# A change to a kernel

A Trainium2 kernel in raw Bass. Each change is traced through the code before it is run; then its result is given, and at the end why.

## The inputs

From the reference program:

~~~python
kernel_name = 'mk_rec_standalone_d1_rec_r8_1b6151'
~~~

The reference program's inputs, by name, type and shape:

~~~text
r_user_dense: float32 [1024, 25]
r_user_id: int32 [1024]
r_item_id: int32 [1024]
r_item_category: int32 [1024]
r_item_dur_bkt: int32 [1024]
r_item_dense: float32 [1024, 3]
r_history_seq: int32 [1024, 200]
L0_rec_user_W: float32 [25000, 64]
L0_rec_item_W: float32 [62500, 64]
L0_rec_cat_W: float32 [1000, 16]
L0_rec_dur_W: float32 [20, 8]
L0_rec_hist_W: float32 [62501, 64]
L0_rec_aW0: float32 [256, 64]
L0_rec_ab0: float32 [64]
L0_rec_aW1: float32 [64, 32]
L0_rec_ab1: float32 [32]
L0_rec_aW2: float32 [32, 1]
L0_rec_ab2: float32 [1]
L0_rec_mW0: float32 [244, 256]
L0_rec_mb0: float32 [256]
L0_rec_mW1: float32 [256, 128]
L0_rec_mb1: float32 [128]
L0_rec_mW2: float32 [128, 1]
L0_rec_mb2: float32 [1]
~~~

## The kernel

This version passes the check below. Parts that the changes do not touch are left out, as marked.

~~~python
from contextlib import ExitStack
import concourse.bass as bass
from concourse import mybir
ACT = mybir.ActivationFunctionType
ALU = mybir.AluOpType
AX = mybir.AxisListType
F32 = mybir.dt.float32
I32 = mybir.dt.int32
U32 = mybir.dt.uint32
def build_recommender(
    nc, user_dense, user_id, item_id, item_category, item_dur_bkt, item_dense, history_seq,
    user_W, item_W, cat_W, dur_W, hist_W, aW0, ab0, aW1, ab1, aW2, ab2,
    mW0, mb0, mW1, mb1, mW2, mb2, out,
):
    P = 128
    BATCH, HISTORY = history_seq.shape
    TILES = BATCH // P
    D = hist_W.shape[1]
    LAST = hist_W.shape[0] - 1
    LAST_KEY = float(-LAST)
    A0, A1 = aW0.shape[1], aW1.shape[1]
    UNIT = 8
    SLOTS = 2
    HALF = UNIT // 2
    N = HALF * P
    BLOCK = SLOTS * UNIT
    BLOCKS = -(-HISTORY // BLOCK)
    COLS = BLOCKS * BLOCK
    HEAD = 4
    LEAST = (HEAD - 1) * BLOCK
    REST_GROUP = 3
    REST_GROUPS = -(-(BLOCKS - HEAD) // REST_GROUP)
    REST_START = HEAD * BLOCK
    C_DIM, DUR_DIM = cat_W.shape[1], dur_W.shape[1]
    UD, ID = user_dense.shape[1], item_dense.shape[1]
    X_UD = 2 * D
    X_ID = X_UD + UD
    X_POOL = X_ID + ID
    X_DIM = X_POOL + D
    X_IDS = X_DIM
    M0, M1 = mW0.shape[1], mW1.shape[1]
    X_HI = X_DIM - P
    CD_AT = -(-X_HI // 32) * 32
    CD = C_DIM + DUR_DIM
    X_K = CD_AT + CD
    LAG = 2
    CAT_CHUNKS = -(-cat_W.shape[0] // P)
    CHUNKS = CAT_CHUNKS + 1
    MASKED = -1000000000.0
    def per_row(ap):
        if len(ap.shape) == 1:
            return ap.rearrange("(p t) -> p t", t=TILES)
        return ap.rearrange("(p t) n -> p t n", t=TILES)
    ctx = ExitStack()
    with ctx:
        def sb(name, shape, dt=F32):
            return ctx.enter_context(nc.sbuf_tensor(name, shape, dt))
        def bank(name):
            return ctx.enter_context(nc.psum_tensor(name, [P, N], F32))
        def sem(name):
            return ctx.enter_context(nc.semaphore(name))
        def slot_sems(name):
            return [sem(f"{name}_{s}") for s in range(SLOTS)]
# ... lines 64 to 93 left out
        wa = sb("wa", [D, A0])
        wb = sb("wb", [D, A0])
        wd = sb("wd", [D, A0])
        w0 = sb("w0", [2 * D, A0])
        w_item = sb("w_item", [D, 2 * A0])
        b0 = sb("b0", [2 * A0, 1])
        w1 = sb("w1", [2 * A0, 2 * A1])
        b1 = sb("b1", [2 * A1, 1])
        w2 = sb("w2", [2 * A1, 2])
        b2 = sb("b2", [P, 1])
        mw0_lo = sb("mw0_lo", [P, M0])
        mw0_hi = sb("mw0_hi", [X_K, M0])
# ... lines 106 to 108 left out
        mbias1 = sb("mbias1", [M1, 1])
        mbias2 = sb("mbias2", [P, 1])
        last_row = sb("last_row", [P, D])
        item_term = sb("item_term", [2 * A0, TILES * P])
        feat = sb("feat", [P, 2, SLOTS, UNIT, 2 * D])
        featT = sb("featT", [2 * D, SLOTS, 2 * N])
        h0 = sb("h0", [2 * A0, SLOTS, N])
        h1 = sb("h1", [2 * A1, SLOTS, N])
        SCORE_COLS = 2 * COLS + UNIT
        scores = sb("scores", [P, SCORE_COLS])
# ... lines 119 to 134 left out
        x_rows = sb("x_rows", [P, TILES, D + UD + ID])
# ... lines 136 to 145 left out
        m1 = sb("m1", [M1, P])
        neg_mbias2 = sb("neg_mbias2", [P, 1])
        z_slots = sb("z_slots", [P, TILES + LAG])
        z = z_slots[:, LAG:]
# ... lines 150 to 166 left out
        history_loaded = sem("history_loaded")
        attention_weights_loaded = sem("attention_weights_loaded")
        mlp_loaded = sem("mlp_loaded")
        weights_cleared = sem("weights_cleared")
        identity_step = sem("identity_step")
        mlp_cleared = sem("mlp_cleared")
# ... lines 173 to 181 left out
        pick_step = sem("pick_step")
        features_picked = sem("features_picked")
        items_landed = sem("items_landed")
        users_landed = sem("users_landed")
        fold_step = sem("fold_step")
        cleared = sem("cleared")
# ... lines 188 to 224 left out
        sort_step = sem("sort_step")
        dve_passed = sem("dve_passed")
        block_sorted = sem("block_sorted")
        pool_step = sem("pool_step")
# ... lines 229 to 233 left out
        history_pooled = sem("history_pooled")
        x_taken = sem("x_taken")
        diagonals_ready = sem("diagonals_ready")
        x_transposed = sem("x_transposed")
        xT_copied = sem("xT_copied")
        one_hot_ready = sem("one_hot_ready")
        cd_summed = sem("cd_summed")
        cd_copied = sem("cd_copied")
        last_x_transposed = sem("last_x_transposed")
        last_xT_copied = sem("last_xT_copied")
        m0_summed = sem("m0_summed")
        m0_ready = sem("m0_ready")
        m1_summed = sem("m1_summed")
        m1_ready = sem("m1_ready")
        m2_summed = sem("m2_summed")
        z_ready = sem("z_ready")
        sigmoid_step = sem("sigmoid_step")
        exp_z = sem("exp_z")
        unsort_step = sem("unsort_step")
        out_stored = sem("out_stored")
        block = ctx.enter_context(nc.Block())
        def blocks_of(columns):
            return (columns + (BLOCK - 1)) >> 4
        block_registers = {}
        def block_at(eng, group, n):
            eng.reg_mov(block_registers[eng], eng.snap(group * REST_GROUP + n + HEAD))
            return eng.snap(block_registers[eng], min_val=HEAD, max_val=BLOCKS - 1)
        def item_of(t):
            return x_slots[:, bass.ds(t + LAG, 1), 0:D]
        def columns_of(eng, t):
            return eng.value_load(needed[0:1, bass.ds(t, 1)], min_val=0, max_val=HISTORY)
        def own_columns_of(eng, t):
            return eng.value_load(own_most[0:1, bass.ds(t, 1)], min_val=0, max_val=HISTORY)
        MLP_LOADS = 16 * (12 + M0 // P)
        ATTENTION_LOADS = 16 * 14
        @block.sync
        def _(sp):
            sp.dma_start(ids[:, 1, :], per_row(user_id)).then_inc(user_ids_loaded, 16)
            sp.dma_start(history[:, :, :], per_row(history_seq)).then_inc(history_loaded, 16)
            sp.wait_ge(mlp_cleared, 1)
            full = cat_W.shape[0] // P
            for dst, src in (
                (cd_rows[:, 0:full, 0:C_DIM], cat_W[0:full * P, :].rearrange("(c p) n -> p c n", p=P)),
                (cd_rows[0:cat_W.shape[0] - full * P, full, 0:C_DIM], cat_W[full * P:, :]),
                (cd_rows[0:dur_W.shape[0], CAT_CHUNKS, C_DIM:CD], dur_W),
                (mw0_lo[:, :], mW0[0:P, :]), (mw0_hi[0:X_HI, :], mW0[P + CD:, :]), (mw0_hi[CD_AT:X_K, :], mW0[P:P + CD, :]),
                (mw1[:, :, :], mW1.rearrange("(c p) n -> p c n", p=P)), (mw2[:, :], mW2),
                *((mbias0[:, m:m + 1], mb0[m * P:(m + 1) * P].rearrange("(p a) -> p a", a=1)) for m in range(M0 // P)),
                (mbias1[:, :], mb1.rearrange("(p a) -> p a", a=1)),
                (mbias2[:, :], mb2.rearrange("(p a) -> p a", a=1).broadcast_to([P, 1])),
                (x_rows[:, :, D:D + UD], per_row(user_dense)),
                (x_rows[:, :, D + UD:], per_row(item_dense)),
            ):
                sp.dma_start(dst, src).then_inc(mlp_loaded, 16)
            base = sp.alloc_register("sp_blocks")
            sp.reg_mov(base, 1)
            blocks_now = sp.alloc_register("sp_blocks_now")
            landed_count = [[sp.alloc_register(f"sp_landed_{b}_{s}") for s in range(SLOTS)] for b in range(2)]
            filled_count = [sp.alloc_register(f"sp_filled_{s}") for s in range(SLOTS)]
            for register in (*landed_count[0], *landed_count[1], *filled_count):
                sp.reg_mov(register, 0)
            sp.wait_ge(attention_weights_loaded, ATTENTION_LOADS)
            sp.wait_ge(needed_ready, 1)
            def gathered(b, s, columns):
                sp.reg_add(landed_count[b][s], landed_count[b][s], 16 * columns)
            def pass_on(b, s):
                sp.wait_ge(landed[b][s], landed_count[b][s])
                sp.sem_inc(rows_ready[s], 1)
            def pass_on_block(b):
                for s in range(SLOTS):
                    gathered(b, s, UNIT)
                    pass_on(b, s)
            def fill(g, s, start):
                sp.wait_ge(hist_kept[s], g)
                sp.wait_ge(transposed_hi[s], g)
                sp.sem_inc(sp_passed, 1)
                sp.dma_start(feat[:, (HEAD - 1) & 1, s, start:UNIT, 0:D],
                             last_row[:, :].unsqueeze(1).broadcast_to([P, UNIT - start, D])).then_inc(filled[s], 16)
                sp.reg_add(filled_count[s], filled_count[s], 16)
                sp.wait_ge(filled[s], filled_count[s])
                sp.sem_inc(sp_passed, 1)
            with sp.Fori(0, TILES) as t:
                columns = own_columns_of(sp, t)
# ... lines 317 to 348 left out
        def _(pool):
            nc.gpsimd.memset(w1[:, :], 0.0).then_inc(weights_cleared, 1)
            nc.gpsimd.memset(w2[:, :], 0.0).then_inc(weights_cleared, 1)
            nc.gpsimd.memset(identity[:, :], 0.0).then_inc(identity_step, 1)
            pool.wait_ge(identity_step, 1)
# ... lines 354 to 361 left out
            for t in range(TILES):
                pool.indirect_dma_start(
                    x_rows[:, t, 0:D], None, user_W,
                    bass.IndirectOffsetOnAxis(ap=ids_clamped[:, 1, t:t + 1], axis=0),
                ).then_inc(users_landed, 16)
            nc.gpsimd.memset(keys_sorted[:, :, :], LAST_KEY).then_inc(cleared, 1)
            pool.wait_ge(ids_step, 2)
# ... lines 369 to 373 left out
            def buffers_free(s, count):
                pool.wait_ge(hist_kept[s], count)
                pool.wait_ge(transposed_hi[s], count)
                pool.sem_inc(pool_passed, 1)
            def gather(b, s, columns, index):
                for k in columns:
                    pool.indirect_dma_start(
                        feat[:, b, s, k, 0:D], None, hist_W,
                        bass.IndirectOffsetOnAxis(ap=index[:, s * UNIT + k:s * UNIT + k + 1], axis=0),
                    ).then_inc(landed[b][s], 16)
# ... lines 384 to 400 left out
                        gather(v & 1, s, range(UNIT), index_head[:, v, :])
                pool.reg_mov(after_odd, 1)
                def gather_columns(start):
                    s, k = divmod(start, UNIT)
                    if k == 0:
                        buffers_free(s, before + (HEAD - 1))
                    gather((HEAD - 1) & 1, s, [k], index_head[:, HEAD - 1, :])
                    if start < BLOCK - 1:
                        with pool.If(columns > LEAST + start + 1):
                            gather_columns(start + 1)
                with pool.If(columns > LEAST):
                    pool.reg_mov(blocks_now, HEAD)
                    pool.reg_mov(after_odd, 0)
                    pool.wait_ge(index_ready[HEAD - 1], t + 1)
                    gather_columns(0)
                    with pool.If(columns > REST_START):
                        with pool.Fori(HEAD, BLOCKS) as v:
                            with pool.If(columns > v * BLOCK):
                                pool.reg_add(rest_count, rest_count, 1)
                                pool.wait_ge(rest_index_ready, rest_count)
                                for s in range(SLOTS):
                                    buffers_free(s, before + v + 1)
                                    gather(0, s, range(UNIT), index_rest)
                        pool.reg_mov(blocks_now, pool.snap(blocks_of(columns)))
                        pool.reg_mov(after_odd, 1)
                pool.reg_add(base, base, blocks_now)
            pool.wait_ge(weights_ready, 1)
            two = slice(BLOCK, 3 * BLOCK)
            nc.gpsimd.tensor_tensor(weighted_two, hist[:, (TILES - 1) & 1, two, :],
                                    own_exp[:, two].unsqueeze(2).broadcast_to([P, 2 * BLOCK, D]), ALU.mult).then_inc(weighted_ready, 1)
        @block.scalar
        def _(act):
            for n, table_ids in ((0, item_id), (2, item_category), (3, item_dur_bkt)):
                act.dma_start(ids[:, n, :], per_row(table_ids)).then_inc(ids_loaded, 16)
            for counted in (*hist_kept, *copied_lo, *copied_hi, *relu0_done, *relu1_done, *scored,
                            x_taken, xT_copied, m0_ready, m1_ready, z_ready):
                act.sem_inc(counted, 1)
            for counted in hist_kept:
                act.sem_inc(counted, 1)
            loads = [
                (wa[:, :], aW0[0:D, :]), (wb[:, :], aW0[D:2 * D, :]), (w0[D:2 * D, :], aW0[2 * D:3 * D, :]),
                (wd[:, :], aW0[3 * D:4 * D, :]),
                (b2[:, :], ab2.rearrange("(p a) -> p a", a=1).broadcast_to([P, 1])),
                (last_row[:, :], hist_W[LAST:LAST + 1, :].broadcast_to([P, D])),
            ]
            for h in range(2):
                loads += [(b0[h * A0:(h + 1) * A0, :], ab0.rearrange("(p a) -> p a", a=1)),
                          (b1[h * A1:(h + 1) * A1, :], ab1.rearrange("(p a) -> p a", a=1))]
            for h in range(2):
                loads += [(w1[h * A0:(h + 1) * A0, h * A1:(h + 1) * A1], aW1),
                          (w2[h * A1:(h + 1) * A1, h:h + 1], aW2)]
            assert 16 * len(loads) == ATTENTION_LOADS
            for n, (dst, src) in enumerate(loads):
                if n == len(loads) - 4:
                    act.wait_ge(weights_cleared, 2)
                act.dma_start(dst, src).then_inc(attention_weights_loaded, 16)
            act.wait_ge(keys_step, 5)
            for t in range(TILES):
                last = nc.scalar.activation(signs[:, t, :], wrapped[:, t, :], ACT.Sign, scale=-1.0, bias=sign_bias[:, :],
                                            accum_out=sign_sums[:, t:t + 1])
            last.then_inc(signs_summed, 1)
            act.wait_ge(attention_weights_loaded, ATTENTION_LOADS)
            act.wait_ge(mlp_loaded, MLP_LOADS)
            nc.scalar.activation(neg_mbias2[:, :], mbias2[:, :], ACT.Copy, scale=-1.0).then_inc(sigmoid_step, 1)
            act.wait_ge(items_transposed, 2)
            nc.scalar.activation(itemT[:, N:2 * N], p_hi[0:D, :], ACT.Copy).then_inc(itemT_copied, 1)
            for c in range(2):
                act.wait_ge(item_term_summed, c + 1)
                nc.scalar.activation(item_term[:, c * N:(c + 1) * N], p_h0[c][:, :], ACT.Identity,
                                     bias=b0[:, :]).then_inc(item_term_ready, 1)
            act.wait_ge(last_transposed, 2)
            nc.scalar.activation(featT[:, 1, N:2 * N], p_hi[:, :], ACT.Copy).then_inc(last_copied_hi, 1)
            act.wait_ge(last_added, 2)
            nc.scalar.activation(h0[:, 1, :], h0[:, 1, :], ACT.Relu).then_inc(last_relu0, 1)
            act.wait_ge(last_l1, 1)
            nc.scalar.activation(h1[:, 1, :], p_h1[0:2 * A1, :], ACT.Relu, bias=b1[:, :]).then_inc(last_relu1, 1)
            act.wait_ge(users_landed, 16 * TILES)
            act.wait_ge(items_landed, 16 * TILES)
            act.wait_ge(needed_ready, 1)
            block_registers[act] = act.alloc_register("act_block")
            base = act.alloc_register("act_blocks")
            act.reg_mov(base, 1)
            late_at = act.alloc_register("act_late_scores")
            act.reg_mov(late_at, 2 * COLS)
            def relu1(s, g):
                act.wait_ge(layer2_done[s], g)
                act.wait_ge(layer1_done[s], g + 1)
                nc.scalar.activation(h1[:, s, :], p_h1[0:2 * A1, :], ACT.Relu, bias=b1[:, :]).then_inc(relu1_done[s], 1)
            def put_scores(s, g, at):
                act.wait_ge(layer2_done[s], g + 1)
                nc.scalar.activation(scores[:, bass.ds(at, UNIT)], p_score[:, s * UNIT:(s + 1) * UNIT], ACT.Identity,
                                     bias=b2[:, :]).then_inc(scored[s], 1)
            def exponentials(t):
                act.wait_ge(max_ready, t + 1)
                nc.scalar.activation(expd[:, :], tile_scores[:, :], ACT.Exp,
                                     bias=neg_max[:, :], accum_out=exp_sum[:, :]).then_inc(exp_ready, 1)
            def act_unit(t, v, g, s, b, between=lambda: None):
                act.wait_ge(rows_ready[s], g)
                nc.scalar.activation(
                    hist[:, bass.ds(t & 1, 1), bass.ds(v * BLOCK + s * UNIT, UNIT), :].rearrange("p a c d -> p (a c) d"),
                    feat[:, b, s, :, 0:D], ACT.Copy).then_inc(hist_kept[s], 1)
                act.wait_ge(transposed_lo[s], g + 1)
                nc.scalar.activation(featT[:, s, 0:N], p_lo[:, :], ACT.Copy).then_inc(copied_lo[s], 1)
                act.wait_ge(transposed_hi[s], g + 2)
                nc.scalar.activation(featT[:, s, N:2 * N], p_hi[:, :], ACT.Copy).then_inc(copied_hi[s], 1)
                relu1(1 - s, g)
                between()
                act.wait_ge(item_added[s], g + 1)
                nc.scalar.activation(h0[:, s, :], h0[:, s, :], ACT.Relu).then_inc(relu0_done[s], 1)
                if s == 0:
                    put_scores(1, g, act.snap(late_at, min_val=0, max_val=SCORE_COLS - UNIT))
                else:
                    put_scores(0, g, (t & 1) * COLS + v * BLOCK)
                    act.reg_mov(late_at, act.snap((t & 1) * COLS + v * BLOCK + UNIT))
            def take_x(t):
                if isinstance(t, int) and t == TILES:
                    act.wait_ge(history_pooled, t + 1)
                act.wait_ge(x_transposed, t + 1)
                nc.scalar.activation(x_now[:, D:2 * D].unsqueeze(1), x_slots[:, bass.ds(t, 1), 0:D], ACT.Copy)
                if isinstance(t, int) and t > TILES:
                    nc.scalar.activation(x_now[:, X_DIM:], x_slots[:, t, 2 * D:], ACT.Copy).then_inc(x_taken, 1)
                else:
                    nc.scalar.activation(x_now[:, X_POOL:].unsqueeze(1), x_slots[:, bass.ds(t, 1), D:], ACT.Copy).then_inc(x_taken, 1)
                act.wait_ge(x_taken, t + 2)
                act.sem_inc(act_passed, 1)
                for n in range(2):
                    ins = nc.scalar.activation(ids_diagonal[:, n, :], identity[:, :], ACT.Copy,
                                               scale=x_now[:, X_IDS + n:X_IDS + n + 1])
                ins.then_inc(diagonals_ready, 1)
            def copy_xT(t):
                act.wait_ge(m0_summed, t + 1)
                act.wait_ge(x_transposed, t + 2)
                if isinstance(t, int) and t > TILES:
                    act.wait_ge(one_hot_ready, t + 2)
                last = nc.scalar.activation(xT_lo[:, :], p_xT[0], ACT.Copy)
                if not (isinstance(t, int) and t > TILES):
                    last = nc.scalar.activation(xT_hi[0:X_HI, :], p_xT[1][0:X_HI, :], ACT.Copy)
                last.then_inc(xT_copied, 1)
            def copy_cd(t):
                act.wait_ge(cd_summed, t + 2)
                nc.scalar.activation(xT_hi[CD_AT:X_K, :], p_cd, ACT.Copy).then_inc(cd_copied, 1)
            def copy_last_xT():
                act.wait_ge(last_x_transposed, 1)
                nc.scalar.activation(xT_hi[0:X_HI, :], p_xT[1][0:X_HI, :], ACT.Copy).then_inc(last_xT_copied, 1)
            def relu_m0(t):
                act.wait_ge(m1_summed, t + 1)
                act.wait_ge(m0_summed, t + 2)
                for m in range(M0 // P):
                    ins = nc.scalar.activation(m0[:, m, :], p_m0[:, m * P:(m + 1) * P], ACT.Relu, bias=mbias0[:, m:m + 1])
                ins.then_inc(m0_ready, 1)
            def relu_m1(t):
                act.wait_ge(m2_summed, t + 1)
                act.wait_ge(m1_summed, t + 2)
                nc.scalar.activation(m1[:, :], p_m1, ACT.Relu, bias=mbias1[:, :]).then_inc(m1_ready, 1)
            def put_z(t):
                act.wait_ge(m2_summed, t + 2)
                nc.scalar.activation(z_slots[:, bass.ds(t, 1)], p_z, ACT.Copy).then_inc(z_ready, 1)
            mlp_steps = {(0, 0): take_x, (0, 1): copy_xT, (1, 0): copy_cd, (1, 1): relu_m0, (2, 0): relu_m1, (2, 1): put_z}
            with act.Fori(0, TILES) as t:
                columns = columns_of(act, t + 1)
                before = act.snap(base, min_val=1, max_val=TILES * BLOCKS + 1)
                act.wait_ge(history_pooled, t + 1)
                act.sem_inc(act_passed, 1)
                act.wait_ge(scores_reset, t + 1)
                act.sem_inc(act_passed, 1)
                for v in range(HEAD - 1):
                    for s in range(SLOTS):
# ... lines 568 to 595 left out
            put_z(TILES + 1)
            act.wait_ge(sigmoid_step, 1)
            act.wait_ge(z_ready, TILES + LAG + 1)
            nc.scalar.activation(z, z, ACT.Exp, scale=-1.0, bias=neg_mbias2[:, :]).then_inc(exp_z, 1)
        @block.tensor
        def _(pe):
            for counted in (*transposed_lo, *transposed_hi, *layer0_done, *layer1_done, *layer2_done,
                            x_transposed, cd_summed, m0_summed, m1_summed, m2_summed):
                pe.sem_inc(counted, 1)
            for counted in transposed_hi:
                pe.sem_inc(counted, 1)
            pe.wait_ge(identity_step, 2)
            pe.wait_ge(order_step, 8)
# ... lines 609 to 612 left out
            pe.wait_ge(items_landed, 16 * TILES)
            for c, dst in enumerate((p_lo, p_hi)):
                for k in range(HALF):
                    last = nc.tensor.transpose(dst[0:D, k * P:(k + 1) * P], x[:, c * HALF + k, 0:D], identity[:, :])
                last.then_inc(items_transposed, 1)
            pe.wait_ge(fold_step, 3)
# ... lines 619 to 622 left out
            pe.wait_ge(last_feat, 2)
            for c, dst in enumerate((p_lo, p_hi)):
                for k in range(HALF):
                    last = nc.tensor.transpose(dst[:, k * P:(k + 1) * P], last_unit[:, c * HALF + k, :], identity[:, :])
                last.then_inc(last_transposed, 1)
            pe.wait_ge(last_copied_lo, 1)
            pe.wait_ge(item_term_ready, 2)
            nc.tensor.matmul(p_h0[1][0:A0, :], w0[:, :], featT[:, 1, 0:N], start=True, stop=True)
            pe.wait_ge(last_copied_hi, 1)
            nc.tensor.matmul(p_h0[1][A0:2 * A0, :], w0[:, :], featT[:, 1, N:2 * N],
                             start=True, stop=True).then_inc(last_l0, 1)
            pe.wait_ge(last_relu0, 1)
            nc.tensor.matmul(p_h1[0:2 * A1, :], w1[:, :], h0[:, 1, :], start=True, stop=True).then_inc(last_l1, 1)
            pe.wait_ge(last_relu1, 1)
            for k in range(HALF):
                last = nc.tensor.matmul(p_score[:, k:UNIT:HALF], h1[:, 1, k * P:(k + 1) * P], w2[:, :],
                                        start=True, stop=True)
            last.then_inc(last_l2, 1)
            pe.wait_ge(last_scored, 1)
            pe.wait_ge(mlp_loaded, MLP_LOADS)
            pe.wait_ge(needed_ready, 1)
            block_registers[pe] = pe.alloc_register("pe_block")
            base = pe.alloc_register("pe_blocks")
            pe.reg_mov(base, 1)
            def layer1(s, g):
                pe.wait_ge(relu1_done[1 - s], g if s == 1 else g + 1)
                pe.wait_ge(relu0_done[s], g if s == 1 else g + 1)
                nc.tensor.matmul(p_h1[0:2 * A1, :], w1[:, :], h0[:, s, :], start=True, stop=True).then_inc(layer1_done[s], 1)
            def layer2(s, g):
                pe.wait_ge(scored[s], g)
                pe.wait_ge(relu1_done[s], g + 1)
                for k in range(HALF):
                    last = nc.tensor.matmul(p_score[:, s * UNIT + k:(s + 1) * UNIT:HALF],
                                            h1[:, s, k * P:(k + 1) * P], w2[:, :], start=True, stop=True)
                last.then_inc(layer2_done[s], 1)
# ... lines 658 to 675 left out
            def transpose_x(t):
                pe.wait_ge(one_hot_ready, t + 1)
                pe.wait_ge(xT_copied, t + 1)
                pe.wait_ge(features_picked, t + 1)
                pe.wait_ge(diagonals_ready, t + 1)
                nc.tensor.transpose(p_xT[0], x_now[:, 0:P], identity[:, :])
                if not (isinstance(t, int) and t > TILES):
                    nc.tensor.transpose(p_xT[1][0:X_HI, :], x_now[:, P:X_DIM], identity[:, :])
                for n in range(2):
                    last = nc.tensor.matmul(p_ids[:, n * P:(n + 1) * P], ones[:, :], ids_diagonal[:, n, :],
                                            start=True, stop=True)
                last.then_inc(x_transposed, 1)
            def sum_cd(t):
                pe.wait_ge(z_ready, t + 1)
                pe.wait_ge(one_hot_ready, t + 2)
                for c in range(CHUNKS):
                    last = nc.tensor.matmul(p_cd, cd_rows[:, c, :], one_hot[:, c, :], start=(c == 0), stop=(c == CHUNKS - 1))
                last.then_inc(cd_summed, 1)
            def transpose_last_x():
                pe.wait_ge(xT_copied, TILES + LAG + 1)
                pe.wait_ge(history_pooled, TILES + LAG)
                nc.tensor.transpose(p_xT[1][0:X_HI, :], x_now[:, P:X_DIM], identity[:, :]).then_inc(last_x_transposed, 1)
                pe.wait_ge(last_xT_copied, 1)
            def sum_m0(t):
                pe.wait_ge(m0_ready, t + 1)
                pe.wait_ge(xT_copied, t + 2)
                pe.wait_ge(cd_copied, t + 1)
                for m in range(M0 // P):
                    nc.tensor.matmul(p_m0[:, m * P:(m + 1) * P], mw0_lo[:, m * P:(m + 1) * P], xT_lo[:, :],
                                     start=True, stop=False)
                    last = nc.tensor.matmul(p_m0[:, m * P:(m + 1) * P], mw0_hi[:, m * P:(m + 1) * P], xT_hi[:, :],
                                            start=False, stop=True)
                last.then_inc(m0_summed, 1)
            def sum_m1(t):
                pe.wait_ge(m1_ready, t + 1)
                pe.wait_ge(m0_ready, t + 2)
                for m in range(M0 // P):
                    last = nc.tensor.matmul(p_m1, mw1[:, m, :], m0[:, m, :], start=(m == 0), stop=(m == M0 // P - 1))
                last.then_inc(m1_summed, 1)
            def sum_m2(t):
                pe.wait_ge(m1_ready, t + 2)
                nc.tensor.matmul(p_z, m1[:, :], mw2[:, :], start=True, stop=True).then_inc(m2_summed, 1)
# ... lines 718 to 750 left out
        def _(dve):
# ... lines 752 to 755 left out
            dve.sem_inc(pool_step, 3)
            nc.vector.memset(sign_bias[:, :], LAST - 0.5).then_inc(cleared, 1)
            for never_written, value in ((ones, 1.0), (masked, MASKED), (own_exp, 0.0), (pooled, 0.0), (scores, 0.0),
                                         (xT_hi, 0.0)):
# ... lines 760 to 804 left out
            nc.vector.tensor_tensor(beats[:, :, :], rank_by[:, :].unsqueeze(1).broadcast_to(by_row),
                                    rank_by[:, :].unsqueeze(2).broadcast_to(by_row), ALU.is_gt).then_inc(order_step, 1)
            dve.wait_ge(order_step, 4)
            nc.vector.tensor_reduce(rank[:, :], beats[:, :, :], op=ALU.add, axis=AX.X).then_inc(order_step, 1)
            dve.wait_ge(order_step, 5)
            dve.wait_ge(cleared, 9)
            nc.vector.tensor_tensor(row_of[:, LAG:LAG + TILES, :], rank[:, :].unsqueeze(1).broadcast_to(by_row),
                                    numbers[:, 1, :].unsqueeze(2).broadcast_to(by_row), ALU.is_equal).then_inc(order_step, 1)
            dve.wait_ge(order_step, 6)
            tile_rows = row_of[:, LAG:LAG + TILES, :]
# ... lines 815 to 827 left out
            def pick_keys(t):
                return nc.vector.tensor_tensor(picked, keys[:, :, :],
                                               row_of[:, bass.ds(t + LAG, 1), :].rearrange("p a r -> p (a r)").unsqueeze(2)
                                               .broadcast_to([P, TILES, HISTORY]), ALU.mult)
            def sum_keys(destination):
                return nc.vector.tensor_reduce(destination, picked.rearrange("p r c -> p c r"), op=ALU.add, axis=AX.X)
            def load_keys():
                return nc.vector.tensor_copy(unsorted[:, :], keys_next[:, :])
            def pick_features(t, picks):
                dve.wait_ge(x_transposed, t + 1)
                dve.wait_ge(pick_step, picks)
                dve.sem_inc(dve_passed, 1)
                products = picked_flat[:, 0:TILES * (D + UD + ID)].rearrange("p (r c) -> p r c", r=TILES)
                nc.vector.tensor_tensor(products, x_rows[:, :, :],
                                        row_of[:, bass.ds(t, 1), :].rearrange("p a r -> p (a r)").unsqueeze(2)
                                        .broadcast_to([P, TILES, D + UD + ID]), ALU.mult).then_inc(pick_step, 1)
                dve.wait_ge(pick_step, picks + 1)
                for destination, source in ((x_now[:, 0:D], products[:, :, 0:D]), (x_now[:, X_UD:X_POOL], products[:, :, D:])):
                    last = nc.vector.tensor_reduce(destination, source.rearrange("p r c -> p c r"), op=ALU.add, axis=AX.X)
                last.then_inc(features_picked, 1)
                dve.wait_ge(features_picked, t + 1)
                dve.sem_inc(pick_step, 1)
            found = top[:, :, :].rearrange("p s c -> p (s c)")
            def sort_block(t, v, sorted_before):
                dve.wait_ge(block_sorted, sorted_before)
                for s in range(SLOTS):
                    dve.wait_ge(sort_step, sorted_before * 4 + 2 * s)
                    dve.sem_inc(dve_passed, 1)
                    nc.vector.max(out=top[:, s, :], in_=unsorted[:, :]).then_inc(sort_step, 1)
                    dve.wait_ge(sort_step, sorted_before * 4 + 2 * s + 1)
                    dve.sem_inc(dve_passed, 1)
                    nc.vector.match_replace(out=unsorted[:, :], in_to_replace=top[:, s, :], in_values=unsorted[:, :],
                                            imm_value=LAST_KEY).then_inc(sort_step, 1)
                nc.vector.tensor_copy(keys_sorted[:, bass.ds(t + 1, 1), bass.ds(v * BLOCK, BLOCK)], found.unsqueeze(1))
            def index_block(destination):
                nc.vector.tensor_scalar(destination, found, -1.0, 0.0, ALU.mult, ALU.max).then_inc(block_sorted, 1)
            def index_head_block(v, sorted_before):
                index_block(index_head[:, v, :])
                dve.wait_ge(block_sorted, sorted_before + 1)
                dve.sem_inc(index_ready[v], 1)
            def index_rest_block(t, v):
                index_block(index_rest_sorted[:, bass.ds(t & 1, 1), bass.ds((v - HEAD) * BLOCK, BLOCK)]
                            .rearrange("p a c -> p (a c)"))
            def pool_block(t, v, pooled_before):
# ... lines 872 to 874 left out
                nc.vector.tensor_tensor(
                    weighted[:, :, :], hist[:, bass.ds(t & 1, 1), columns, :].rearrange("p a c d -> p (a c) d"),
                    own_exp[:, columns].unsqueeze(2).broadcast_to([P, BLOCK, D]), ALU.mult).then_inc(pool_step, 1)
                dve.wait_ge(pool_step, pooled_before * 3 + 1)
                nc.vector.tensor_reduce(part[:, :], weighted[:, :, :].rearrange("p c d -> p d c"), op=ALU.add,
# ... lines 880 to 882 left out
                dve.wait_ge(pool_step, pooled_before * 3 + 3)
                dve.sem_inc(dve_passed, 1)
            pick_keys(0).then_inc(keys_step, 1)
            dve.wait_ge(keys_step, 7)
# ... lines 887 to 900 left out
            dve.wait_ge(counts_step, 4)
            dve.wait_ge(attention_weights_loaded, ATTENTION_LOADS)
            nc.vector.tensor_tensor(w0[0:D, :], wa[:, :], wd[:, :], ALU.add).then_inc(fold_step, 1)
            for h in range(2):
                nc.vector.tensor_tensor(w_item[:, h * A0:(h + 1) * A0], wb[:, :], wd[:, :],
                                        ALU.subtract).then_inc(fold_step, 1)
            dve.wait_ge(items_transposed, 1)
            nc.vector.tensor_copy(itemT[:, 0:N], p_lo[0:D, :]).then_inc(itemT_copied, 1)
            last_rows = last_row[:, :].unsqueeze(1).broadcast_to([P, TILES, D])
            nc.vector.tensor_copy(last_unit[:, :, 0:D], last_rows).then_inc(last_feat, 1)
            dve.wait_ge(items_landed, 16 * TILES)
# ... lines 912 to 919 left out
            for h in range(2):
                part_rows = slice(h * A0, (h + 1) * A0)
                nc.vector.tensor_tensor(h0[part_rows, 1, :], p_h0[1][part_rows, :], item_term[part_rows, h * N:(h + 1) * N],
                                        ALU.add).then_inc(last_added, 1)
# ... lines 924 to 935 left out
            dve.wait_ge(last_l2, 1)
            nc.vector.tensor_scalar(last_score[:, :], p_score[:, 0:TILES], b2[:, :], None, ALU.add).then_inc(last_scored, 1)
            dve.wait_ge(last_scored, 1)
            block_registers[dve] = dve.alloc_register("dve_block")
# ... lines 940 to 945 left out
            TILE_STEPS = 8
            TILE_PICKS = 4
            def softmax(t, steps_before):
# ... lines 949 to 951 left out
                dve.wait_ge(tile_step, steps_before + 3)
                dve.sem_inc(dve_passed, 1)
                nc.vector.copy_predicated(tile_scores[:, :], padding[:, :], masked[:, :]).then_inc(tile_step, 1)
                dve.wait_ge(tile_step, steps_before + 4)
                nc.vector.tensor_reduce(neg_max[:, :], tile_scores[:, :], op=ALU.max, axis=AX.X, negate=True).then_inc(max_ready, 1)
                dve.wait_ge(exp_ready, t + 1)
                nc.vector.reciprocal(inv_sum[:, :], exp_sum[:, :]).then_inc(tile_step, 1)
                nc.vector.scalar_tensor_tensor(out=last_exp[:, :].unsqueeze(1), in0=tile_keys, scalar=LAST_KEY,
                                               in1=expd[:, :].unsqueeze(1), op0=ALU.is_le, op1=ALU.mult,
                                               accum_out=last_exp_sum[:, :]).then_inc(tile_step, 1)
                dve.wait_ge(tile_step, steps_before + 6)
                nc.vector.tensor_tensor(own_exp[:, 0:HISTORY], expd[:, :], last_exp[:, :], ALU.subtract).then_inc(tile_step, 1)
                nc.vector.tensor_scalar(pooled[:, :], last_row[:, :], last_exp_sum[:, :], None, ALU.mult).then_inc(tile_step, 1)
                dve.wait_ge(tile_step, steps_before + 8)
                dve.sem_inc(dve_passed, 1)
            def finish_pooling(t):
                nc.vector.tensor_scalar(x_slots[:, bass.ds(t, 1), D:2 * D], pooled[:, :].unsqueeze(1),
                                        inv_sum[:, :], None, ALU.mult).then_inc(history_pooled, 1)
            def dve_unit(t, g, s, b, between):
                dve.wait_ge(rows_ready[s], g)
                nc.vector.tensor_tensor(feat[:, b, s, :, D:2 * D], feat[:, b, s, :, 0:D],
                                        item_of(t).broadcast_to([P, UNIT, D]), ALU.mult).then_inc(product_ready[s], 1)
                between()
                dve.wait_ge(layer1_done[s], g + s)
                dve.wait_ge(layer0_done[s], g + 1)
                nc.vector.tensor_tensor(
                    h0[:, s, :].rearrange("p (k b) -> p k b", k=HALF), p_h0[s][:, :].rearrange("p (k b) -> p k b", k=HALF),
                    item_term[:, bass.ds(t * P, P)].unsqueeze(1).broadcast_to([P, HALF, P]),
                    ALU.add).then_inc(item_added[s], 1)
            def mark_ids(t):
                dve.wait_ge(cd_summed, t + 1)
                if isinstance(t, int) and t > TILES:
                    dve.wait_ge(x_transposed, t + 2)
                else:
                    dve.wait_ge(xT_copied, t + 2)
                nc.vector.tensor_tensor(one_hot[:, 0:CAT_CHUNKS, :], p_ids[:, 0:P].unsqueeze(1).broadcast_to([P, CAT_CHUNKS, P]),
                                        row_numbers[:, :].unsqueeze(2).broadcast_to([P, CAT_CHUNKS, P]), ALU.is_equal)
                nc.vector.tensor_tensor(one_hot[:, CAT_CHUNKS, :], p_ids[:, P:2 * P], row_numbers[:, 0:1].broadcast_to([P, P]),
                                        ALU.is_equal).then_inc(one_hot_ready, 1)
            columns_at = [dve.alloc_register(f"dve_columns_{name}") for name in ("before", "now", "next", "most")]
            dve.reg_mov(columns_at[0], 0)
            dve.reg_mov(columns_at[1], columns_of(dve, 1))
            dve.reg_mov(columns_at[2], columns_of(dve, 2))
            dve.reg_mov(columns_at[3], dve.value_load(needed_most[0:1, 0:1], min_val=0, max_val=HISTORY))
            with dve.Fori(0, TILES) as t:
                columns_before, columns, columns_next, columns_most = (
                    dve.snap(register, min_val=0, max_val=HISTORY) for register in columns_at)
                before = dve.snap(base, min_val=1, max_val=(TILES - 1) * BLOCKS + 1)
                sorted_before = dve.snap(before + blocks_of(columns))
                pooled_before = dve.snap(pooled_base, min_val=1, max_val=TILES * BLOCKS + 1)
                steps_before = dve.snap(t * TILE_STEPS)
                picks = dve.snap(t * TILE_PICKS + 2)
                dve.wait_ge(sort_step, sorted_before * 4)
                dve.wait_ge(pick_step, picks)
                load_keys().then_inc(tile_step, 1)
                nc.vector.tensor_copy(scores[:, bass.ds((t & 1) * COLS, COLS)],
                                      last_score[:, bass.ds(t, 1)].broadcast_to([P, COLS])).then_inc(scores_reset, 1)
                dve.wait_ge(tile_step, steps_before + 1)
                dve.sem_inc(dve_passed, 1)
                for v in range(HEAD - 1):
                    def sort_next():
                        sort_block(t + 1, v, sorted_before + v)
                        if v == 0:
                            pick_features(t, picks)
                        if v == 1:
                            mark_ids(t)
                        if v == 2:
                            dve.wait_ge(pick_step, picks + 2)
                            pick_keys(t + 2).then_inc(pick_step, 1)
                    def pool_last():
                        index_head_block(v, sorted_before + v)
                        if v == 0:
                            dve.wait_ge(scored[1], before + 1)
                            softmax(t, steps_before)
                        with dve.If(columns_before > v * BLOCK):
                            pool_block(t + 1, v, pooled_before + v)
                        if v == 2:
                            dve.wait_ge(pick_step, picks + 3)
                            sum_keys(keys_next[:, :]).then_inc(pick_step, 1)
# ... lines 1031 to 1035 left out
                with dve.If(columns_most > LEAST):
                    v = HEAD - 1
                    with dve.If(columns > LEAST):
                        def sort_next():
                            with dve.If(columns_next > LEAST):
                                sort_block(t + 1, v, sorted_before + v)
                        def pool_last():
                            with dve.If(columns_next > LEAST):
                                index_head_block(v, sorted_before + v)
                            with dve.If(columns_before > LEAST):
                                pool_block(t + 1, v, pooled_before + v)
# ... lines 1047 to 1050 left out
                    with dve.If(columns_most > REST_START):
                        with dve.Fori(0, REST_GROUPS) as group:
                            with dve.If(columns_most > group * (REST_GROUP * BLOCK) + REST_START):
                                with dve.Fori(0, REST_GROUP) as n:
                                    start = dve.snap((group * REST_GROUP + n) * BLOCK + REST_START)
                                    with dve.If(columns > start):
# ... lines 1057 to 1062 left out
                                        dve.wait_ge(rest_index_ready, rest_count)
                                        dve.sem_inc(dve_passed, 1)
                                        def sort_next():
                                            with dve.If(columns_next > start):
                                                sort_block(t + 1, v, sorted_before + v)
                                                index_rest_block(t + 1, v)
                                        def pool_last():
                                            with dve.If(columns_before > start):
                                                pool_block(t + 1, v, pooled_before + v)
                                        dve_unit(t, before + v, 0, 0, sort_next)
                                        dve_unit(t, before + v, 1, 0, pool_last)
                                    with dve.Else():
                                        with dve.If(columns_before > start):
                                            v = block_at(dve, group, n)
                                            pool_block(t + 1, v, pooled_before + v)
                                        dve.sem_inc(dve_passed, 1)
                finish_pooling(t + 1)
                dve.wait_ge(history_pooled, t + 2)
                dve.sem_inc(dve_passed, 1)
                dve.reg_add(base, base, dve.snap(blocks_of(columns)))
                dve.reg_add(pooled_base, pooled_base, dve.snap(blocks_of(columns_before)))
# ... lines 1084 to 1091 left out
            softmax(TILES, TILES * TILE_STEPS - 1)
            dve.sem_inc(weights_ready, 1)
            pool_block(TILES - 1, 0, pooled_before)
            mark_ids(TILES)
# ... lines 1096 to 1100 left out
            dve.wait_ge(pool_step, pooled_before * 3 + 9)
            dve.sem_inc(dve_passed, 1)
            mark_ids(TILES + 1)
            with dve.If(columns > LEAST):
# ... lines 1105 to 1114 left out
            dve.wait_ge(exp_z, 2)
            nc.vector.reciprocal(z, z).then_inc(sigmoid_step, 1)
            dve.wait_ge(sigmoid_step, 2)
            nc.vector.tensor_tensor(beats[:, :, :], z.unsqueeze(1).broadcast_to(by_row),
                                    tile_rows.rearrange("p t r -> p r t"), ALU.mult).then_inc(unsort_step, 1)
            dve.wait_ge(unsort_step, 1)
            nc.vector.tensor_reduce(scores_out[:, :], beats[:, :, :], op=ALU.add, axis=AX.X).then_inc(unsort_step, 1)
_INS = ['r_user_dense', 'r_user_id', 'r_item_id', 'r_item_category', 'r_item_dur_bkt', 'r_item_dense', 'r_history_seq',
# ... lines 1123 to 1125 left out
def kernel(**inputs):
# ... lines 1127 to 1132 left out
    for name in _INS:
        a = np.ascontiguousarray(inputs[name])
        arrays[f"in_{name}"] = a
        args.append(nc.dram_tensor(f"in_{name}", a.shape, _mybir.dt.from_np(a.dtype), kind="ExternalInput").ap())
    batch = inputs['r_history_seq'].shape[0]
    out = nc.dram_tensor("out_0", [batch], _mybir.dt.float32, kind="ExternalOutput").ap()
# ... lines 1139 to 1142 left out
~~~

## The check

Each version is built for the chip and then run in the instruction-level simulator with its race detector on. The run must end, and the outputs must be finite and agree with the reference within bounds. A version can fail by a data race, a semaphore race, a deadlock, NaN or inf, wrong values, a read of memory that it has not written, or a refusal by the build. The simulator fills memory that was never written with NaN and refuses most reads of bytes that still belong to an earlier tile.

## Change 1, to the kernel above

~~~diff
--- before.py
+++ after.py
@@ -270,6 +270,23 @@
         def _(sp):
             sp.dma_start(ids[:, 1, :], per_row(user_id)).then_inc(user_ids_loaded, 16)
             sp.dma_start(history[:, :, :], per_row(history_seq)).then_inc(history_loaded, 16)
+            loads = [
+                (wa[:, :], aW0[0:D, :]), (wb[:, :], aW0[D:2 * D, :]), (w0[D:2 * D, :], aW0[2 * D:3 * D, :]),
+                (wd[:, :], aW0[3 * D:4 * D, :]),
+                (b2[:, :], ab2.rearrange("(p a) -> p a", a=1).broadcast_to([P, 1])),
+                (last_row[:, :], hist_W[LAST:LAST + 1, :].broadcast_to([P, D])),
+            ]
+            for h in range(2):
+                loads += [(b0[h * A0:(h + 1) * A0, :], ab0.rearrange("(p a) -> p a", a=1)),
+                          (b1[h * A1:(h + 1) * A1, :], ab1.rearrange("(p a) -> p a", a=1))]
+            for h in range(2):
+                loads += [(w1[h * A0:(h + 1) * A0, h * A1:(h + 1) * A1], aW1),
+                          (w2[h * A1:(h + 1) * A1, h:h + 1], aW2)]
+            assert 16 * len(loads) == ATTENTION_LOADS
+            for n, (dst, src) in enumerate(loads):
+                if n == len(loads) - 4:
+                    sp.wait_ge(weights_cleared, 2)
+                sp.dma_start(dst, src).then_inc(attention_weights_loaded, 16)
             sp.wait_ge(mlp_cleared, 1)
             full = cat_W.shape[0] // P
             for dst, src in (
@@ -437,31 +454,12 @@
                 act.sem_inc(counted, 1)
             for counted in hist_kept:
                 act.sem_inc(counted, 1)
-            loads = [
-                (wa[:, :], aW0[0:D, :]), (wb[:, :], aW0[D:2 * D, :]), (w0[D:2 * D, :], aW0[2 * D:3 * D, :]),
-                (wd[:, :], aW0[3 * D:4 * D, :]),
-                (b2[:, :], ab2.rearrange("(p a) -> p a", a=1).broadcast_to([P, 1])),
-                (last_row[:, :], hist_W[LAST:LAST + 1, :].broadcast_to([P, D])),
-            ]
-            for h in range(2):
-                loads += [(b0[h * A0:(h + 1) * A0, :], ab0.rearrange("(p a) -> p a", a=1)),
-                          (b1[h * A1:(h + 1) * A1, :], ab1.rearrange("(p a) -> p a", a=1))]
-            for h in range(2):
-                loads += [(w1[h * A0:(h + 1) * A0, h * A1:(h + 1) * A1], aW1),
-                          (w2[h * A1:(h + 1) * A1, h:h + 1], aW2)]
-            assert 16 * len(loads) == ATTENTION_LOADS
-            for n, (dst, src) in enumerate(loads):
-                if n == len(loads) - 4:
-                    act.wait_ge(weights_cleared, 2)
-                act.dma_start(dst, src).then_inc(attention_weights_loaded, 16)
             act.wait_ge(keys_step, 5)
             for t in range(TILES):
                 last = nc.scalar.activation(signs[:, t, :], wrapped[:, t, :], ACT.Sign, scale=-1.0, bias=sign_bias[:, :],
                                             accum_out=sign_sums[:, t:t + 1])
             last.then_inc(signs_summed, 1)
             act.wait_ge(attention_weights_loaded, ATTENTION_LOADS)
-            act.wait_ge(mlp_loaded, MLP_LOADS)
-            nc.scalar.activation(neg_mbias2[:, :], mbias2[:, :], ACT.Copy, scale=-1.0).then_inc(sigmoid_step, 1)
             act.wait_ge(items_transposed, 2)
             nc.scalar.activation(itemT[:, N:2 * N], p_hi[0:D, :], ACT.Copy).then_inc(itemT_copied, 1)
             for c in range(2):
@@ -474,6 +472,8 @@
             nc.scalar.activation(h0[:, 1, :], h0[:, 1, :], ACT.Relu).then_inc(last_relu0, 1)
             act.wait_ge(last_l1, 1)
             nc.scalar.activation(h1[:, 1, :], p_h1[0:2 * A1, :], ACT.Relu, bias=b1[:, :]).then_inc(last_relu1, 1)
+            act.wait_ge(mlp_loaded, MLP_LOADS)
+            nc.scalar.activation(neg_mbias2[:, :], mbias2[:, :], ACT.Copy, scale=-1.0).then_inc(sigmoid_step, 1)
             act.wait_ge(users_landed, 16 * TILES)
             act.wait_ge(items_landed, 16 * TILES)
             act.wait_ge(needed_ready, 1)
~~~

### Trace

1. Hunk 1: `sp` gains the 14-entry `loads` list (`wa`, `wb`, `w0`, `wd`, `b2`, `last_row`, `b0`, `b1`, `w1`, `w2`), a `weights_cleared` wait and 14 DMAs incrementing `attention_weights_loaded`, ahead of `mlp_cleared`. Hunk 2: `act` loses these and its `weights_cleared` wait; the `mlp_loaded` wait and `neg_mbias2` copy leave their early place. Hunk 3: that pair reappears after `last_relu1`, before `users_landed`.

2. Count. The first list has 6 entries, the first `h` loop adds 4, the second adds 4, giving 14. 16*14 = 224 = `ATTENTION_LOADS`. Entry 10 is the first `w1` load, and n == 10 waits for `weights_cleared` 2. The two increments come from Pool's first two memsets, which wait for nothing printed. Memset before load is therefore ordered by completion for both `w1` and `w2`.

3. Can `sp` block itself? Its new order is `user_ids_loaded`, `history_loaded`, ten loads, wait for 2, four loads, `mlp_cleared`, MLP loads, then `attention_weights_loaded` 224. The 224 is complete without anything after it, and Pool's memsets need no `sp` increment. No cycle forms.

4. Who reads the moved destinations, and did any rely on `act` having issued them? `act` still waits 224 before using `b0` and `b1`. DVE waits 224 before `w0[0:D, :]`, `w_item`, `last_row` and `b2`. PE reads `w0` after `fold_step` 3, which follows DVE's wait. It reads `w1` after `last_relu0` and `w2` after `last_relu1`, both following `act`'s wait. `sp` waits 224 before `fill` reads `last_row`. Pool has no printed reader.

5. Mixed increments on one semaphore: all printed waits on `attention_weights_loaded` ask for the full 224. The Trainium skill's DMA page says intermediate values do not tell which bytes have landed, and only full counts are used. Nothing is ambiguous there.

6. `sp` queue order gives no completion order, so does any moved DMA overlap an older one? `ids`, `history` and the weight tiles are separate tensors. `w0[D:2 * D, :]` and DVE's `w0[0:D, :]` use different partitions. The operands are plain or broadcast-source copies without cast, and SP and ACT both issue the HWDGE form.

7. Moved `mlp_loaded` wait: value is 16*(12 + M0/P). For the fixed part, `cd_rows` gives 3, `mw0` 3, `mw1` and `mw2` 2, `mbias1` and `mbias2` 2, `x_rows` 2: 12. The total is reachable. `act` waits for it after `last_relu1`; `sp` needs `weights_cleared` 2 and `mlp_cleared`, the latter's writer not shown, but `act` now waits for less beforehand. No new deadlock edge appears.

8. Which reads depended on the early wait? On `act`, `mbias0`, `mbias1` and `mbias2` are used only after the new place. PE has its own `pe.wait_ge(mlp_loaded, MLP_LOADS)` before `cd_rows`, `mw0`, `mw1` and `mw2`.

9. DVE reads `x_rows[:, :, D:]` in `pick_features(0)`. The old chain was `act` `mlp_loaded`, `last_relu1`, PE `last_l2`, DVE. In the new version `last_relu1` precedes the wait, so this chain no longer carries it. For t = 0, `x_transposed` 1 is met by PE's preset, and `rows_ready` comes from `sp`, which never waits for `mlp_loaded` in printed lines. Does DVE hold its own wait?

10. The same product reads `x_rows[:, :, 0:D]`, written under `users_landed`. `act` waits for `users_landed` only after `last_relu1`, in both versions, so that wait was never part of this chain. Since the starting version is race-free, DVE needs some other ordering for them, probably a direct wait in lines 924 to 935 or nearby. Whether an `mlp_loaded` wait stands beside it is in omitted lines; they cannot be counted either way. This remains the open risk.

11. `neg_mbias2` raises `sigmoid_step` to 1 before the loop; `put_z` is followed by `act.wait_ge(sigmoid_step, 1)`, and DVE's reciprocal makes 2 only after `exp_z`. The two increments stay ordered. The neighbours write `h1` and wait for `users_landed`; no bytes are shared with `neg_mbias2`.

12. Weighing: no printed line gives a certain failure. The riskiest read is DVE's first use of `x_rows[:, :, D:]`, whose transitive order through `last_relu1` is gone; a race is possible if no direct DVE wait exists. The user columns show DVE already needs an ordering independent of `act`'s `users_landed` wait. The moved loads themselves close through the 224 waits and `sp.wait_ge(weights_cleared, 2)`. The forecast is a pass, with a data race as the alternative.

Verdict before the run: it passes the check (chance of passing: 74 in 100).

### Result

The version failed with a data race.

~~~text
RaceCondition: Single-core race (core 0)
READ(x_rows) without proper synchronization with prior op WRITE(x_rows) that updates mlp_loaded to 208, but this READ only waited on mlp_loaded >= 0. The prior op is SDMA packets on HWDGE queue of SP (qSPDynamicHW) engines 0,1,2,3,4,5,6,7,8,9,10,11,12,13,14,15 (#28 on engine 0).
Prior Instruction I-82 :  SP DMACopy out=[dt.float32@x_rows_set+64:[[736, 128], [92, 8], [1, 25]]] in=[dt.float32@in_r_user_dense_set:[[25, 1024], [1, 1], [1, 25]]] queue=qSPDynamicHW mode=Copy oob_is_err=True cce_op=AluOpType.bypass single_packet=False ant_dge_precooked=False  update:S[mlp_loaded]+=16
Current Instruction I-2380 : DVE TensorTensor out=[dt.float32@wrapped_set:[[1600, 128], [1, 736]]] in=[dt.float32@x_rows_set:[[736, 128], [1, 736]], dt.float32@row_of_set:R[DVE_tmp_2383][[96, 128], [1, 8], [0, 92]]] op=AluOpType.mult  update:S[pick_step]++1
~~~

## Trying a fix

Step 9 names this read: DVE's product in `pick_features` against SP's `user_dense` load, the thirteenth of fourteen, hence `mlp_loaded` 208. "Waited on `mlp_loaded` >= 0" answers its question about `dve`. Only DVE lacks a direct wait; it must ask for `MLP_LOADS`, 224, covering `item_dense` too.

~~~diff
--- before.py
+++ after.py
@@ -935,4 +935,5 @@
                             index_rest_block(0, v)
             dve.wait_ge(last_l2, 1)
+            dve.wait_ge(mlp_loaded, MLP_LOADS)
             nc.vector.tensor_scalar(last_score[:, :], p_score[:, 0:TILES], b2[:, :], None, ALU.add).then_inc(last_scored, 1)
             dve.wait_ge(last_scored, 1)
~~~

The full count, 16*(12 + 2) = 224, now precedes every `pick_features`, so both dense loads have landed. The old `last_l2` chain already held DVE here until `mlp_loaded` was complete, so no new dependency cycle should arise. The wait changes no increment. PE and `act` keep their own waits. The remaining risk is a second fault later in the loop or in unprinted lines, which the early stop could hide; it looks small. Chance of passing: 91 in 100.

The patched version passed the check.

The run confirms that the direct DVE wait cures the fault; the patched version was not run on a chip. It also holds back the `last_score` addition, which reads none of the MLP loads; by the printed lines the wait could stand anywhere before the first `pick_features`. "Only DVE lacks a direct wait" holds among the printed readers of those loads: Pool and `sp` print none either, but none of their printed lines reads those loads.

## Why change 1 failed

By the Trainium skill's DMA page, a load's data is known to have landed only at the full semaphore count, so here DVE needs the full count of `mlp_loaded`, directly or through a chain, before it reads the dense columns. Before the change, `act` waited early, and `last_relu1`, PE's score matmuls and `dve.wait_ge(last_l2, 1)` carried the order to DVE. A chip could also read stale bytes whenever the load is late; no chip run is shown.

The trace in hindsight. Step 9 found the cause: "this chain no longer carries it". Step 10 then turned from it. It argued that the user columns must have "some other ordering", "probably a direct wait", and step 12 used that as support for a pass. The patched version passed without an added `users_landed` wait, so the check does find the user columns ordered; the printed lines do not settle by what. That ordering need not cover the loads under `mlp_loaded`, which is a different semaphore raised by a different queue.

The printed code already showed how the kernel before the change ordered the dense columns. It also showed that `pick_features` waits before its product only for `x_transposed` and `pick_step`, and that PE's `mlp_loaded` wait comes after `last_scored`. With a complete chain in the passing code, a direct DVE wait would have been redundant, so the earlier pass was no evidence that one existed.

Step 8 is true for `act` and PE; the DVE reader, which completes its list, comes only in step 9. The count of 12 fixed loads in step 7 agrees with the code.

To carry over. When a wait on a DMA semaphore is moved past a semaphore increment on the same engine, list the engines that learned of the DMA through that increment. Require for each of their accesses to the bytes that the DMA writes another order after its completion, direct or through a chain; a wait on the semaphore of a neighbouring load on a different queue does not by itself give it.
